# How far the Scalar engine's adjacency-sign stage runs ahead of the Vector engine's code stage in the main pipeline

A Trainium2 kernel in raw Bass, reviewed for correctness before it was run.

## The reference

~~~python
import numpy as np
import jax
import jax.numpy as jnp
def _softmax(x, axis=-1):
    return jax.nn.softmax(x, axis=axis)
def _gelu(x):
    return jax.nn.gelu(x, approximate=True)
def _silu(x):
    return jax.nn.silu(x)
def _sigmoid(x):
    return jax.nn.sigmoid(x)
def _layernorm(x, axis=-1, eps=1e-05):
    m = jnp.mean(x, axis=axis, keepdims=True)
    v = jnp.var(x, axis=axis, keepdims=True)
    return (x - m) / jnp.sqrt(v + eps)
def _scatter_add(tgt, idx, src, axis=0):
    return tgt.at[idx].add(src)
def _segment_sum(src, seg, n):
    return jax.ops.segment_sum(src, seg, n)
kernel_name = 'mk_adj_preln_d1_adj_r2_d8f14c'
def setup_inputs(seed: int=0):
    np.random.seed(seed)
    _w = jnp.asarray
    def _rec_inputs():
        import jax
        import jax.numpy as jnp
        _gk = jax.random.key(seed)
        x = -0.0005207 + 1.001 * jax.random.normal(jax.random.fold_in(_gk, 1), (4096, 128), jnp.float32)
        _a = jax.random.bernoulli(jax.random.fold_in(_gk, 2), 0.000488281, (4096, 4096))
        _a = jnp.logical_or(_a, jnp.swapaxes(_a, -1, -2))
        _a = jnp.logical_or(_a, jnp.eye(4096, dtype=bool))
        adj = _a.astype(jnp.int32)
        return (x, adj)
    x, adj = _rec_inputs()
    def _L0_gnn_setup():
        import jax, jax.numpy as jnp
        import numpy as np
        N = 4096
        D_IN = 128
        D_OUT = 128
        NEG_INF = -9000000000000000.0
        key = jax.random.key(seed)
        k1, k2, k3, k4 = jax.random.split(key, 4)
        node_features = jax.random.normal(k1, (N, D_IN), dtype=jnp.float32)
        adjacency_matrix = jax.random.randint(k2, (N, N), 0, 2, dtype=jnp.int32)
        W = jax.random.normal(k3, (D_OUT, D_IN), dtype=jnp.float32) / np.sqrt(D_IN)
        b_W = jnp.zeros((D_OUT,), dtype=jnp.float32)
        a_vec = jax.random.normal(k4, (2 * D_OUT,), dtype=jnp.float32) / np.sqrt(2 * D_OUT)
        b_a = jnp.zeros((1,), dtype=jnp.float32)
        return {'node_features': node_features, 'adjacency_matrix': adjacency_matrix, 'W': W, 'b_W': b_W, 'a_vec': a_vec, 'b_a': b_a}
    _L0_gnn_all = _L0_gnn_setup()
    _L0_gnn_in = {k: v for k, v in _L0_gnn_all.items() if k in ('W', 'b_W', 'a_vec', 'b_a')}
    del _L0_gnn_all
    return {'x': x, 'adj': adj, 'L0_gnn_W': _L0_gnn_in['W'], 'L0_gnn_b_W': _L0_gnn_in['b_W'], 'L0_gnn_a_vec': _L0_gnn_in['a_vec'], 'L0_gnn_b_a': _L0_gnn_in['b_a']}
def reference(x, adj, L0_gnn_W, L0_gnn_b_W, L0_gnn_a_vec, L0_gnn_b_a):
    import jax
    import jax.numpy as jnp
    def _L0_gnn_ref(node_features, adjacency_matrix, W, b_W, a_vec, b_a):
        import jax, jax.numpy as jnp
        import numpy as np
        N = 4096
        D_IN = 128
        D_OUT = 128
        NEG_INF = -9000000000000000.0
        h = node_features @ W.T + b_W
        a1, a2 = (a_vec[:D_OUT], a_vec[D_OUT:])
        e = (h @ a1)[:, None] + (h @ a2)[None, :] + b_a[0]
        e = jnp.where(e > 0, e, 0.2 * e)
        scores = jnp.where(adjacency_matrix > 0, e, jnp.float32(NEG_INF))
        attention = jax.nn.softmax(scores, axis=1)
        h_prime = attention @ h
        return h_prime
    h = jnp.maximum(_layernorm(x, axis=-1), 0.0)
    x = x + _L0_gnn_ref(h, adj, L0_gnn_W, L0_gnn_b_W, L0_gnn_a_vec, L0_gnn_b_a)
    return x
_drawn_inputs = setup_inputs
def setup_inputs(seed=0):
    import zlib
    import numpy as np
    out = dict(_drawn_inputs(seed))
    spreads = {'L0_gnn_b_W': (0.0, 0.1)}
    factors = {}
    for name, (base, spread) in spreads.items():
        noise = np.random.default_rng([zlib.crc32(name.encode()), seed]).standard_normal(out[name].shape)
        drawn = base * np.exp(spread * noise) if base else spread * noise
        out[name] = jnp.asarray(drawn.astype(out[name].dtype))
    for name, factor in factors.items():
        out[name] = (out[name] * factor).astype(out[name].dtype)
    return out
~~~

## The kernel before

This version passed the check below.

~~~python
import math
from contextlib import ExitStack
import concourse.bass as bass
from concourse import mybir
P = 128
ALU = mybir.AluOpType
ACT = mybir.ActivationFunctionType
F32 = mybir.dt.float32
I32 = mybir.dt.int32
BF16 = mybir.dt.bfloat16
F16 = mybir.dt.float16
AX_X = mybir.AxisListType.X
AX_XY = mybir.AxisListType.XY
RMAX = bass.bass_isa.ReduceOp.max
LN_EPS = 1e-5
SLOPE = 0.2
NEG_INF = -9e15
LOW_SCALE = 2048.0
SHIFT = 11 * math.log(2.0)
SHIFT_MAX = 2.75
SPREAD_MAX = 12.0
def gat_layer_kernel(nc, x, adj, W, b_W, a_vec, b_a, out):
    N, DIN = x.shape
    DOUT = W.shape[0]
    assert DIN == P and DOUT == P and N % P == 0
    NT = N // P
    NF = DOUT + 1
    BT = 8
    BC = BT * P
    NB = N // BC
    QC = N // 2
    PER = 2
    NIT = NT // PER
    LEAD = 2
    AHEAD = 3
    CT = 4
    NCH = NT // CT
    STEPS = 8
    with ExitStack() as ctx:
        def sb(name, shape, dt):
            return ctx.enter_context(nc.sbuf_tensor(name, shape, dt))
        def sem(name):
            return ctx.enter_context(nc.semaphore(name))
        adj_sb = sb("adj_sb", [P, 2 * PER, QC], I32)
        sgn = sb("sgn", [P, PER, N], BF16)
        code = sb("code", [P, PER, N], BF16)
        t_row = sb("t_row", [P, N], F32)
        ct = sb("ct", [P, 4, BC], F16)
        dt_ = sb("dt_", [P, 4, BC], F16)
        U = sb("U", [P, NT, 2 * NF], F16)
        V = sb("V", [P, NT, 2 * NF], F16)
        H = sb("H", [P, NT, NF], F32)
        x_sb = sb("x_sb", [P, NT, DIN], F32)
        Z = sb("Z", [P, NT, NF], F32)
        hT = sb("hT", [P, CT * P * 2], F32)
        fin = sb("fin", [P, PER, 2, 2 * NF], F32)
        mix = sb("mix", [P, PER, 3, DOUT], F32)
        Wn = sb("Wn", [P, DIN], F32)
        WT = sb("WT", [P, DOUT + 2], F32)
        a_sb = sb("a_sb", [P, 2], F32)
        b_col = sb("b_col", [P, 1], F32)
        b_row = sb("b_row", [P, DOUT], F32)
        ba_row = sb("ba_row", [P, 1], F32)
        ident = sb("ident", [P, P], F32)
        identb = sb("identb", [P, P], BF16)
        ones = sb("ones", [P, P], F32)
        wa2 = sb("wa2", [P, P], F32)
        bbc = sb("bbc", [P, P], F32)
        stats = sb("stats", [P, NT, 6], F32)
        mv = sb("mv", [P, NT, 2], F32)
        rstd = sb("rstd", [P, 2, NT], F32)
        cc = sb("cc", [P, 2], F32)
        scol = sb("scol", [P, NT], F32)
        negs = sb("negs", [P, NT], F32)
        tcol = sb("tcol", [P, NT], F32)
        zz = sb("zz", [P, 4, NT], F32)
        ab = sb("ab", [P, 2, NT], F32)
        ew = sb("ew", [P, 4, NT], F32)
        tmx = sb("tmx", [P, 2, NCH], F32)
        tt = sb("tt", [P, 10], F32)
        gg = sb("gg", [P, 8], F32)
        den = sb("den", [P, NT], F32)
        rg = sb("rg", [P, NT], F32)
        low_unit = sb("low_unit", [P, DOUT], F32)
        rden = sb("rden", [P, NT], F32)
        bad = sb("bad", [P, NT + 4], F32)
        flag = sb("flag", [P, 1], I32)
        c_half = sb("c_half", [P, 1], F32)
        c_one = sb("c_one", [P, 1], F32)
        c_eps = sb("c_eps", [P, 1], F32)
        uf = sb("uf", [P, 2, CT, NF], F32)
        wsq = uf[:, 0, 0, 0:DIN]
        vf = sb("vf", [P, 2, CT, NF], F32)
        vd = sb("vd", [P, 2, CT, NF], F32)
        tx = sb("tx", [P, 3], F32)
        warm = sb("warm", [P, 1], F32)
        ps_t = ctx.enter_context(nc.psum_tensor("ps_t", [P, 4, 512], F32))
        ps_a = ctx.enter_context(nc.psum_tensor("ps_a", [P, 4, 512], F32))
        def tbank(i):
            return ps_t[:, i, :].bitcast(BF16)
        s_adj = [sem(f"s_adj{i}") for i in range(2 * PER)]
        s_x = [sem(f"s_x{i}") for i in range(NCH // 2)]
        s_w = sem("s_w")
        s_cst = sem("s_cst")
        s_bbc = sem("s_bbc")
        s_wsq = sem("s_wsq")
        s_wT = sem("s_wT")
        s_wTs = sem("s_wTs")
        s_wa = sem("s_wa")
        s_was = sem("s_was")
        s_dve = sem("s_dve")
        s_act = sem("s_act")
        s_pl = sem("s_pl")
        s_g = sem("s_g")
        s_var = sem("s_var")
        s_std = sem("s_std")
        s_xn = sem("s_xn")
        s_xT = sem("s_xT")
        s_hT = sem("s_hT")
        s_h = sem("s_h")
        s_hs = sem("s_hs")
        s_tr = sem("s_tr")
        s_z = sem("s_z")
        s_ew = sem("s_ew")
        u_low = sem("u_low")
        v_scaled = sem("v_scaled")
        v_high = sem("v_high")
        v_left = sem("v_left")
        v_low = sem("v_low")
        s_b = sem("s_b")
        s_R = sem("s_R")
        s_s = sem("s_s")
        s_gate = sem("s_gate")
        s_st = sem("s_st")
        s_hd = sem("s_hd")
        s_tp = sem("s_tp")
        s_neg = sem("s_neg")
        s_ab = sem("s_ab")
        s_idb = sem("s_idb")
        s_xb = sem("s_xb")
        sgn_ready = sem("sgn_ready")
        code_ready = sem("code_ready")
        tp_ready = sem("tp_ready")
        d_ready = sem("d_ready")
        c_ready = sem("c_ready")
        mm_done = sem("mm_done")
        fin_a = sem("fin_a")
        fin_b = sem("fin_b")
        s_den = sem("s_den")
        s_rden = sem("s_rden")
        s_rg = sem("s_rg")
        p_low = sem("p_low")
        p_sum = sem("p_sum")
        p_att = sem("p_att")
        res_ready = sem("res_ready")
        s_out = sem("s_out")
        s_bad = sem("s_bad")
        s_flag = sem("s_flag")
        g_adj = sem("g_adj")
        g_dve = sem("g_dve")
        g_sc = sem("g_sc")
        g_exp = sem("g_exp")
        g_tp = sem("g_tp")
        g_ev = sem("g_ev")
        g_mm = sem("g_mm")
        g_res = sem("g_res")
        g_out = sem("g_out")
        adj_t = adj.rearrange("(g p) n -> p g n", p=P)
        x_t = x.rearrange("(g p) d -> p g d", p=P)
        out_t = out.rearrange("(g p) d -> p g d", p=P)
        def chained(eng, s):
            count = [0]
            def step(ins):
                count[0] += 1
                ins.then_inc(s, 1)
                eng.wait_ge(s, count[0])
            return step
        with nc.Block() as block:
            def rounds(eng, body, first=1):
                for it in range(first):
                    body(it)
                with eng.Fori(first, NIT - 1) as it:
                    body(it)
                body(NIT - 1)
            def past(eng, s, it, per, value):
                if isinstance(it, int):
                    if per * it + value > 0:
                        eng.wait_ge(s, per * it + value)
                else:
                    eng.wait_ge(s, it * per + value)
            def last_round(it):
                return isinstance(it, int) and it == NIT - 1
            def hooked(step, before):
                def body(it):
                    for n in range(PER * NB):
                        if isinstance(it, int) and it == 0 and n in before:
                            before[n]()
                        step(it, n)
                return body
            def finish_step(k, stage):
                return NB * (k + 1) + LEAD + stage
            def finishes(it, n, stages, finish):
                for k in range(PER):
                    for stage in stages:
                        back, at = divmod(finish_step(k, stage), PER * NB)
                        if at == n and not (isinstance(it, int) and it < back):
                            finish(it - back, k, stage)
            def finishes_after(stages, finish):
                for k in range(PER):
                    for stage in stages:
                        if finish_step(k, stage) >= PER * NB:
                            finish(NIT - 1, k, stage)
            @block.sync
            def _(sp):
                def load_x(c):
                    r = slice(2 * c * CT, 2 * (c + 1) * CT)
                    sp.dma_start(x_sb[:, r, :], x_t[:, r, :]).then_inc(s_x[c], 16)
                load_x(0)
                sp.dma_start(Wn[:], W).then_inc(s_w, 16)
                for k in range(2):
                    sp.dma_start(a_sb[:, k:k + 1], a_vec[k * P:(k + 1) * P].rearrange("(p a) -> p a", a=1)
                                 ).then_inc(s_w, 16)
                sp.dma_start(b_col[:], b_W.rearrange("(p a) -> p a", a=1)).then_inc(s_w, 16)
                for c in range(1, NCH // 2):
                    load_x(c)
                sp.dma_start(ba_row[:], b_a.rearrange("(a n) -> a n", a=1).to_broadcast([P, 1])).then_inc(s_b, 16)
                sp.dma_start(b_row[:], b_W.rearrange("(a n) -> a n", a=1).to_broadcast([P, DOUT])).then_inc(s_b, 16)
                for h in range(2 * PER):
                    sp.dma_start(adj_sb[:, h, :],
                                 adj_t[:, h // 2, (h % 2) * QC:(h % 2 + 1) * QC]).then_inc(s_adj[h], 16)
                def load(it):
                    tile = [sp.snap(it * PER + k) if not isinstance(it, int) else it * PER + k for k in range(PER)]
                    for h in range(2 * PER):
                        past(sp, sgn_ready, it, 2 * PER, h + 1 - 2 * PER)
                        sp.dma_start(adj_sb[:, h:h + 1, :],
                                     adj_t[:, bass.ds(tile[h // 2], 1), (h % 2) * QC:(h % 2 + 1) * QC]
                                     ).then_inc(s_adj[h], 16)
                def store(it):
                    first = it * PER if isinstance(it, int) else sp.snap(it * PER)
                    past(sp, res_ready, it, PER, PER)
                    sp.dma_start(out_t[:, bass.ds(first, PER), :],
                                 Z[:, bass.ds(first, PER), 0:DOUT]).then_inc(s_out, 16)
                load(1)
                with sp.Fori(2, NIT) as it:
                    load(it)
                    store(it - 2)
                store(NIT - 2)
                store(NIT - 1)
                sp.wait_ge(s_out, 16 * NIT)
            @block.scalar
            def _(act):
                def signs(it, h):
                    past(act, s_adj[h], it, 16, 16)
                    past(act, code_ready, it, PER * NB, 2 * h + 2 - PER * NB)
                    nc.scalar.activation(sgn[:, h // 2, (h % 2) * QC:(h % 2 + 1) * QC], adj_sb[:, h, :], ACT.Sign,
                                         bias=c_half[:, 0:1]).then_inc(sgn_ready, 1)
                def c_part(it, n):
                    past(act, d_ready, it, PER * NB, n + 1)
                    past(act, mm_done, it, PER * NB, n + 1 - 4)
                    nc.scalar.activation(ct[:, n % 4, :], tbank(n % 4), ACT.Relu,
                                         bias=c_one[:, 0:1]).then_inc(c_ready, 1)
                def finish(it, k, stage):
                    past(act, mm_done, it, PER * NB, NB * (k + 1))
                    past(act, res_ready, it, PER, k + 1 - PER)
                    nc.scalar.activation(fin[:, k, 0, :], ps_a[:, 2 * k, 0:2 * NF], ACT.Copy,
                                         scale=ab[:, 0, bass.ds(it * PER + k, 1)]).then_inc(fin_a, 1)
                def relu_chunk(c):
                    act.wait_ge(s_xT, c + 1)
                    if c >= 2:
                        act.wait_ge(s_h, c - 1)
                    nc.scalar.activation(hT[:, (c % 2) * 512:(c % 2) * 512 + 512], ps_t[:, c % 2, :],
                                         ACT.Relu).then_inc(s_hT, 1)
                def take_chunk(c):
                    act.wait_ge(s_h, c + 1)
                    nc.scalar.activation(t_row[:, c * 512:(c + 1) * 512], ps_t[:, 2 + c % 2, :],
                                         ACT.Identity, bias=cc[:, 1:2]).then_inc(s_tr, 1)
                    act.wait_ge(s_st, c + 1)
                    k = 2 * (c % 2)
                    nc.scalar.activation(
                        H[:, c * CT:(c + 1) * CT, 0:DOUT].rearrange("p (k a) n -> p k a n", k=2),
                        ps_a[:, k:k + 2, 0:2 * (DOUT + 2)].rearrange("p k (a n) -> p k a n", a=2)[:, :, :, 0:DOUT],
                        ACT.Copy).then_inc(s_hs, 1)
                def high(c):
                    act.wait_ge(v_scaled, c + 1)
                    nc.scalar.activation(V[:, c * CT:(c + 1) * CT, 0:NF], vf[:, c % 2], ACT.Copy).then_inc(v_high, 1)
                def low(c):
                    act.wait_ge(v_left, c + 1)
                    nc.scalar.activation(V[:, c * CT:(c + 1) * CT, NF:2 * NF], vd[:, c % 2], ACT.Copy,
                                         scale=LOW_SCALE).then_inc(v_low, 1)
                def std(q):
                    r = slice(2 * CT * q, 2 * CT * (q + 1))
                    act.wait_ge(s_var, q + 1)
                    nc.scalar.activation(rstd[:, 0, r], mv[:, r, 1], ACT.Sqrt, bias=c_eps[:, 0:1]).then_inc(s_std, 1)
                def weights(q):
                    r = slice(2 * CT * q, 2 * CT * (q + 1))
                    if q == 0:
                        act.wait_ge(s_R, 1)
                    act.wait_ge(s_st, 2 * q + 2)
                    nc.scalar.activation(ew[:, 0, r], tcol[:, r], ACT.Exp, bias=tt[:, 2:3]).then_inc(s_ew, 1)
                    nc.scalar.activation(ew[:, 1, r], tcol[:, r], ACT.Exp, bias=tt[:, 3:4],
                                         scale=SLOPE).then_inc(s_ew, 1)
                def row_factors():
                    act.wait_ge(s_z, 2)
                    nc.scalar.activation(ab[:, 0, :], zz[:, 1, :], ACT.Exp)
                    nc.scalar.activation(ab[:, 1, :], zz[:, 3, :], ACT.Exp).then_inc(s_ab, 1)
                act.wait_ge(s_cst, 1)
                std(0)
                act.wait_ge(s_wsq, 1)
                nc.scalar.activation(gg[:, 1:2], gg[:, 0:1], ACT.Sqrt).then_inc(s_wsq, 1)
                relu_chunk(0)
                act.wait_ge(s_was, 3)
                after = {
                    2: [(high, 0)],
                    3: [(weights, 1), (high, 1), (low, 0)],
                    4: [(lambda h: signs(0, h), 0), (high, 2), (low, 1)],
                    5: [(weights, 2), (high, 3), (low, 2)],
                    6: [(lambda h: signs(0, h), 1), (high, 4), (low, 3)],
                    7: [(weights, 3), (lambda h: signs(0, h), 2)],
                }
                for c in range(NCH):
                    if c == 0:
                        std(1)
                    if c + 1 < NCH:
                        relu_chunk(c + 1)
                    take_chunk(c)
                    if c < 2:
                        std(c + 2)
                    if c == 1:
                        weights(0)
                    for piece, at in after.get(c, []):
                        piece(at)
                def split_v(*pieces):
                    for kind, c in pieces:
                        kind(c)
                before = {
                    0: lambda: split_v((high, 5), (low, 4)),
                    1: lambda: split_v((high, 6), (low, 5)),
                    2: lambda: split_v((high, 7), (low, 6), (low, 7)),
                    3: row_factors,
                }
                def step(it, n):
                    if n % 2 == 0:
                        h = n // 2 + AHEAD
                        if h < 2 * PER:
                            signs(it, h)
                        elif not last_round(it):
                            signs(it + 1, h - 2 * PER)
                    c_part(it, n)
                    finishes(it, n, [0], finish)
                rounds(act, hooked(step, before), first=2)
                finishes_after([0], finish)
            @block.vector
            def _(dve):
                step_ = chained(dve, s_dve)
                def codes(it, n):
                    past(dve, sgn_ready, it, 2 * PER, n // 2 + 1)
                    past(dve, tp_ready, it, PER * NB, n + 1 - PER * NB)
                    r = slice((n % NB) * BC, (n % NB + 1) * BC)
                    nc.vector.scalar_tensor_tensor(code[:, n // NB, r], t_row[:, r],
                                                   negs[:, bass.ds(it * PER + n // NB, 1)],
                                                   sgn[:, n // NB, r], ALU.is_gt, ALU.add).then_inc(code_ready, 1)
                def d_part(it, n):
                    past(dve, tp_ready, it, PER * NB, n + 1)
                    past(dve, mm_done, it, PER * NB, n + 1 - 4)
                    nc.vector.tensor_scalar(dt_[:, n % 4, :], tbank(n % 4), 1.0, None,
                                            ALU.is_equal).then_inc(d_ready, 1)
                def finish(it, k, stage):
                    g = bass.ds(it * PER + k, 1)
                    if stage == 1:
                        past(dve, fin_a, it, PER, k + 1)
                        nc.vector.scalar_tensor_tensor(fin[:, k, 1, :], ps_a[:, 2 * k + 1, 0:2 * NF],
                                                       ab[:, 1, g], fin[:, k, 0, :],
                                                       ALU.mult, ALU.add).then_inc(fin_b, 1)
                    elif stage == 2:
                        past(dve, fin_b, it, PER, k + 1)
                        nc.vector.scalar_tensor_tensor(den[:, g], fin[:, k, 1, 2 * NF - 1:2 * NF], 1.0 / LOW_SCALE,
                                                       fin[:, k, 1, DOUT:NF], ALU.mult, ALU.add).then_inc(s_den, 1)
                    elif stage == 3:
                        past(dve, s_den, it, PER, k + 1)
                        nc.vector.reciprocal(rden[:, g], den[:, g]).then_inc(s_rden, 1)
                    else:
                        past(dve, s_rden, it, PER, k + 1)
                        nc.vector.tensor_scalar(rg[:, g], rden[:, g], gg[:, 3:4], None,
                                                ALU.mult).then_inc(s_rg, 1)
                def statistics(q):
                    dve.wait_ge(s_x[q], 16)
                    for g in range(2 * CT * q, 2 * CT * (q + 1)):
                        last = nc.vector.bn_stats(stats[:, g, :], x_sb[:, g, :])
                    step_(last)
                    for g in range(2 * CT * q, 2 * CT * (q + 1)):
                        last = nc.vector.bn_aggr(mv[:, g, :], stats[:, g, :])
                    last.then_inc(s_var, 1)
                def inverse(q):
                    r = slice(2 * CT * q, 2 * CT * (q + 1))
                    dve.wait_ge(s_std, q + 1)
                    step_(nc.vector.reciprocal(rstd[:, 1, r], rstd[:, 0, r]))
                def normalise(c):
                    for g in range(c * CT, (c + 1) * CT):
                        last = nc.vector.tensor_scalar(Z[:, g, 0:DIN], x_sb[:, g, :], mv[:, g, 0:1],
                                                       rstd[:, 1, g:g + 1], ALU.subtract, ALU.mult)
                    last.then_inc(s_xn, 1)
                def s_and_t(c):
                    k = 2 * (c % 2)
                    r = slice(c * CT, (c + 1) * CT)
                    v = ps_a[:, k:k + 2, 0:2 * (DOUT + 2)].rearrange("p k (a n) -> p k a n", a=2)
                    dve.wait_ge(s_h, c + 1)
                    nc.vector.tensor_scalar(scol[:, r].rearrange("p (k a) -> p k a", k=2), v[:, :, :, DOUT],
                                            cc[:, 0:1], None, ALU.add).then_inc(s_s, 1)
                    nc.vector.tensor_scalar(tcol[:, r].rearrange("p (k a) -> p k a", k=2), v[:, :, :, DOUT + 1],
                                            cc[:, 1:2], None, ALU.add).then_inc(s_st, 1)
                    dve.wait_ge(s_s, c + 1)
                    nc.vector.tensor_scalar(negs[:, r], scol[:, r], -1.0, None, ALU.mult).then_inc(s_neg, 1)
                def split_u(c):
                    r = slice(c * CT, (c + 1) * CT)
                    dve.wait_ge(s_ew, 2 * (c // 2) + 2)
                    dve.wait_ge(s_hs, c + 1)
                    step_(nc.vector.tensor_tensor(uf[:, 0], H[:, r, :],
                                                  ew[:, 0, r].to_broadcast([P, CT, NF]), ALU.mult))
                    step_(nc.vector.tensor_copy(U[:, r, 0:NF], uf[:, 0]))
                    if c >= 1:
                        dve.wait_ge(u_low, c)
                    step_(nc.vector.tensor_tensor(uf[:, 1], uf[:, 0], U[:, r, 0:NF], ALU.subtract))
                    nc.vector.tensor_scalar(U[:, r, NF:2 * NF], uf[:, 1], LOW_SCALE, None, ALU.mult).then_inc(u_low, 1)
                statistics(0)
                dve.wait_ge(s_w, 64)
                step_(nc.vector.tensor_tensor(wsq, Wn[:], Wn[:], ALU.mult))
                nc.vector.tensor_reduce(gg[:, 0:1], wsq, AX_X, ALU.add).then_inc(s_wsq, 1)
                dve.wait_ge(s_cst, 1)
                nc.vector.tensor_scalar(bbc[:], ones[:], b_col[:, 0:1], None, ALU.mult).then_inc(s_bbc, 1)
                nc.vector.tensor_scalar(H[:, :, DOUT], ones[:, 0:NT], 1.0, None, ALU.mult).then_inc(s_hd, 1)
                inverse(0)
                normalise(0)
                dve.wait_ge(s_wsq, 2)
                nc.vector.tensor_scalar(gg[:, 2:3], gg[:, 1:2], 1.01 * float(DIN) ** 0.5, 1e-30,
                                        ALU.mult, ALU.max).then_inc(s_g, 1)
                normalise(1)
                dve.wait_ge(s_g, 2)
                step_(nc.vector.reciprocal(gg[:, 6:7], gg[:, 3:4]))
                dve.wait_ge(s_wT, 1)
                nc.vector.tensor_scalar(WT[:, 0:DOUT], ps_a[:, 0, 0:DOUT], gg[:, 6:7], None, ALU.mult).then_inc(s_wTs, 1)
                dve.wait_ge(s_wa, 1)
                nc.vector.tensor_copy(WT[:, DOUT:DOUT + 2], ps_a[:, 1, 0:2]).then_inc(s_was, 1)
                nc.vector.tensor_scalar(wa2[:], ones[:], ps_a[:, 1, 1:2], None, ALU.mult).then_inc(s_was, 1)
                step_(nc.vector.tensor_copy(cc[:], ps_a[:, 2, 0:2]))
                dve.wait_ge(s_b, 32)
                nc.vector.tensor_tensor(cc[:, 0:1], cc[:, 0:1], ba_row[:], ALU.add).then_inc(s_was, 1)
                dve.wait_ge(s_was, 3)
                def scale_point():
                    dve.wait_ge(s_tp, 2)
                    nc.vector.tensor_scalar(tt[:, 2:3], tx[:, 0:1], -1.0, SHIFT, ALU.mult, ALU.add)
                    nc.vector.tensor_scalar(tt[:, 3:4], tx[:, 0:1], -SLOPE, SHIFT, ALU.mult, ALU.add).then_inc(s_R, 1)
                def batch_codes(n):
                    dve.wait_ge(s_neg, 1)
                    dve.wait_ge(s_tr, 2 * n + 2)
                    codes(0, n)
                def first_maximum():
                    dve.wait_ge(s_st, 1)
                    nc.vector.tensor_reduce(tt[:, 0:1], tcol[:, 0:CT], AX_X, ALU.max).then_inc(s_tp, 1)
                def rest(q):
                    statistics(q)
                    inverse(q)
                def both(c):
                    normalise(c)
                    normalise(c + 1)
                rest(1)
                both(2)
                s_and_t(0)
                first_maximum()
                statistics(2)
                s_and_t(1)
                scale_point()
                inverse(2)
                both(4)
                statistics(3)
                s_and_t(2)
                inverse(3)
                both(6)
                split_u(0)
                s_and_t(3)
                split_u(1)
                s_and_t(4)
                split_u(2)
                s_and_t(5)
                split_u(3)
                batch_codes(0)
                s_and_t(6)
                split_u(4)
                batch_codes(1)
                s_and_t(7)
                split_u(5)
                dve.wait_ge(s_st, NCH)
                nc.vector.tensor_reduce(tt[:, 4:5], tcol[:], AX_X, ALU.max)
                nc.vector.tensor_reduce(tt[:, 5:6], tcol[:], AX_X, ALU.min, negate=True).then_inc(s_tp, 1)
                dve.wait_ge(s_neg, NCH)
                dve.wait_ge(s_tr, NCH)
                def row_exponents():
                    dve.wait_ge(s_tp, 4)
                    step_(nc.vector.tensor_tensor(tt[:, 6:7], tx[:, 1:2], tx[:, 0:1], ALU.subtract))
                    nc.vector.tensor_scalar(tt[:, 7:8], tt[:, 6:7], SLOPE, None, ALU.mult)
                    nc.vector.tensor_tensor(tt[:, 8:9], tx[:, 1:2], tx[:, 2:3], ALU.add)
                    nc.vector.tensor_scalar(zz[:, 0, :], scol[:], tx[:, 1:2], 1.0 - SLOPE, ALU.add, ALU.mult)
                    step_(nc.vector.tensor_scalar(zz[:, 2, :], scol[:], tx[:, 1:2], SLOPE - 1.0, ALU.add, ALU.mult))
                    nc.vector.tensor_scalar(zz[:, 1, :], zz[:, 0, :], 0.0, tt[:, 6:7], ALU.min,
                                            ALU.subtract).then_inc(s_z, 1)
                    nc.vector.tensor_scalar(zz[:, 3, :], zz[:, 2, :], 0.0, tt[:, 7:8], ALU.min,
                                            ALU.subtract).then_inc(s_z, 1)
                    nc.vector.tensor_scalar(bad[:, NT:NT + 1], tt[:, 8:9], SPREAD_MAX, -1.0, ALU.is_le, ALU.mult)
                    nc.vector.tensor_scalar(bad[:, NT + 1:NT + 2], tt[:, 6:7], SHIFT_MAX, -1.0, ALU.is_le,
                                            ALU.mult).then_inc(s_gate, 1)
                def step(it, n):
                    if n + LEAD < PER * NB:
                        codes(it, n + LEAD)
                    elif not last_round(it):
                        codes(it + 1, n + LEAD - PER * NB)
                    d_part(it, n)
                    finishes(it, n, [1, 2, 3, 4], finish)
                before = {1: lambda: split_u(6), 2: lambda: (split_u(7), row_exponents())}
                rounds(dve, hooked(step, before))
                finishes_after([1, 2, 3, 4], finish)
                dve.wait_ge(s_den, NT)
                dve.wait_ge(s_gate, 1)
                nc.vector.tensor_scalar(bad[:, 0:NT], den[:], 0.0, -1.0, ALU.is_gt, ALU.mult).then_inc(s_bad, 1)
                dve.wait_ge(s_bad, 1)
                nc.vector.tensor_reduce(bad[:, NT + 2:NT + 3], bad[:, 0:NT + 2], AX_X, ALU.max).then_inc(s_bad, 1)
                dve.wait_ge(s_bad, 3)
                nc.vector.tensor_scalar(flag[:], bad[:, NT + 3:NT + 4], 1.0, None, ALU.add).then_inc(s_flag, 1)
            @block.gpsimd
            def _(pool):
                step = chained(pool, s_pl)
                nc.gpsimd.memset(ones[:], 1.0)
                nc.gpsimd.memset(c_half[:], -0.5)
                nc.gpsimd.memset(c_one[:], -1.0)
                nc.gpsimd.memset(c_eps[:], LN_EPS)
                step(nc.gpsimd.memset(ident[:], 0.0))
                nc.gpsimd.affine_select(out=ident[:], in_=ident[:], compare_op=ALU.not_equal, fill=1.0,
                                        base=0, pattern=[[-1, P]], channel_multiplier=1).then_inc(s_cst, 1)
                pool.wait_ge(s_cst, 1)
                nc.gpsimd.tensor_copy(identb[:], ident[:]).then_inc(s_idb, 1)
                nc.gpsimd.memset(low_unit[:], 1.0 / LOW_SCALE).then_inc(s_idb, 1)
                pool.wait_ge(s_g, 1)
                nc.gpsimd.partition_all_reduce(gg[:, 3:4], gg[:, 2:3], P, RMAX).then_inc(s_g, 1)
                pool.wait_ge(s_tp, 1)
                nc.gpsimd.partition_all_reduce(tx[:, 0:1], tt[:, 0:1], P, RMAX).then_inc(s_tp, 1)
                def scale_v(c):
                    r = slice(c * CT, (c + 1) * CT)
                    pool.wait_ge(s_ew, 2 * (c // 2) + 2)
                    pool.wait_ge(s_hs, c + 1)
                    if c >= 2:
                        pool.wait_ge(v_left, c - 1)
                    nc.gpsimd.tensor_tensor(vf[:, c % 2], H[:, r, :],
                                            ew[:, 1, r].to_broadcast([P, CT, NF]), ALU.mult).then_inc(v_scaled, 1)
                def left_v(c):
                    pool.wait_ge(v_high, c + 1)
                    if c >= 2:
                        pool.wait_ge(v_low, c - 1)
                    nc.gpsimd.tensor_tensor(vd[:, c % 2], vf[:, c % 2], V[:, c * CT:(c + 1) * CT, 0:NF],
                                            ALU.subtract).then_inc(v_left, 1)
                pool.wait_ge(s_hd, 1)
                scale_v(0)
                for c in range(NCH):
                    if c + 1 < NCH:
                        scale_v(c + 1)
                    left_v(c)
                pool.wait_ge(s_tp, 3)
                nc.gpsimd.partition_all_reduce(tx[:, 1:3], tt[:, 4:6], P, RMAX).then_inc(s_tp, 1)
                pool.wait_ge(s_xn, NCH)
                pool.wait_ge(s_b, 32)
                for q in range(NCH // 2):
                    r = slice(2 * CT * q, 2 * CT * (q + 1))
                    nc.gpsimd.tensor_tensor(x_sb[:, r, :], x_sb[:, r, :],
                                            b_row[:].rearrange("p (a n) -> p a n", a=1).to_broadcast([P, 2 * CT, DIN]),
                                            ALU.add).then_inc(s_xb, 1)
                pool.wait_ge(s_idb, 2)
                pool.wait_ge(s_xb, NCH // 2)
                with pool.Fori(0, NIT) as it:
                    for k in range(PER):
                        g = bass.ds(it * PER + k, 1)
                        pool.wait_ge(fin_b, it * PER + k + 1)
                        nc.gpsimd.tensor_tensor(mix[:, k, 0, :], fin[:, k, 1, NF:2 * NF - 1], low_unit[:],
                                                ALU.mult).then_inc(p_low, 1)
                        pool.wait_ge(p_low, it * PER + k + 1)
                        nc.gpsimd.tensor_tensor(mix[:, k, 1, :], mix[:, k, 0, :],
                                                fin[:, k, 1, 0:DOUT], ALU.add).then_inc(p_sum, 1)
                        pool.wait_ge(p_sum, it * PER + k + 1)
                        pool.wait_ge(s_rg, it * PER + k + 1)
                        nc.gpsimd.tensor_tensor(mix[:, k, 2, :], mix[:, k, 1, :],
                                                rg[:, g].to_broadcast([P, DOUT]), ALU.mult).then_inc(p_att, 1)
                        pool.wait_ge(p_att, it * PER + k + 1)
                        nc.gpsimd.tensor_tensor(Z[:, g, 0:DOUT], mix[:, k, 2:3, :], x_sb[:, g, :],
                                                ALU.add).then_inc(res_ready, 1)
                pool.wait_ge(s_bad, 2)
                nc.gpsimd.partition_all_reduce(bad[:, NT + 3:NT + 4], bad[:, NT + 2:NT + 3], P,
                                               RMAX).then_inc(s_bad, 1)
            @block.tensor
            def _(pe):
                def transposes(it, n):
                    past(pe, code_ready, it, PER * NB, n + 1)
                    past(pe, c_ready, it, PER * NB, n + 1 - 4)
                    for j in range(BT):
                        col = (n % NB) * BC + j * P
                        ins = nc.tensor.transpose(tbank(n % 4)[:, j * P:(j + 1) * P],
                                                  code[:, n // NB, col:col + P], identb[:])
                    ins.then_inc(tp_ready, 1)
                def products(it, n):
                    k = n // NB
                    past(pe, c_ready, it, PER * NB, n + 1)
                    if isinstance(it, int) and it == 0 and n < NB:
                        pe.wait_ge(u_low, 2 * n + 2)
                        pe.wait_ge(v_low, 2 * n + 2)
                    if n % NB == 0:
                        past(pe, fin_b, it, PER, k + 1 - PER)
                    for j in range(BT):
                        jt = (n % NB) * BT + j
                        for m, (part, data) in enumerate(((ct, U), (dt_, V))):
                            ins = nc.tensor.matmul(ps_a[:, 2 * k + m, 0:2 * NF], part[:, n % 4, j * P:(j + 1) * P],
                                                   data[:, jt, :], start=(jt == 0), stop=(jt == NT - 1))
                    ins.then_inc(mm_done, 1)
                pe.wait_ge(s_cst, 1)
                pe.wait_ge(s_w, 64)
                nc.tensor.transpose(ps_a[:, 0, 0:P], Wn[:], ident[:]).then_inc(s_wT, 1)
                pe.wait_ge(s_bbc, 1)
                nc.tensor.matmul(ps_a[:, 1, 0:2], Wn[:], a_sb[:], start=True, stop=True)
                nc.tensor.matmul(ps_a[:, 2, 0:2], bbc[:], a_sb[:], start=True, stop=True).then_inc(s_wa, 1)
                def turn_chunk(c):
                    pe.wait_ge(s_xn, c + 1)
                    if c >= 2:
                        pe.wait_ge(s_hT, c - 1)
                    for j in range(CT):
                        last = nc.tensor.transpose(ps_t[:, c % 2, j * P:(j + 1) * P],
                                                   Z[:, c * CT + j, 0:DIN], ident[:])
                    last.then_inc(s_xT, 1)
                turn_chunk(0)
                pe.wait_ge(s_was, 3)
                pe.wait_ge(s_wTs, 1)
                for c in range(NCH):
                    if c + 1 < NCH:
                        turn_chunk(c + 1)
                    pe.wait_ge(s_hT, c + 1)
                    if c >= 2:
                        pe.wait_ge(s_hs, c - 1)
                        pe.wait_ge(s_tr, c - 1)
                    h = hT[:, (c % 2) * 512:(c % 2) * 512 + 512]
                    for j in range(CT):
                        at = (j % 2) * (DOUT + 2)
                        nc.tensor.matmul(ps_a[:, 2 * (c % 2) + j // 2, at:at + DOUT + 2],
                                         h[:, j * P:(j + 1) * P], WT[:], start=(j % 2 == 0), stop=(j % 2 == 1),
                                         skip_group_check=True)
                    nc.tensor.matmul(ps_t[:, 2 + c % 2, :], wa2[:], h, start=True, stop=True).then_inc(s_h, 1)
                pe.wait_ge(s_idb, 2)
                pe.wait_ge(s_tr, NCH)
                pe.wait_ge(s_hs, NCH)
                def step(it, n):
                    if n + LEAD < PER * NB:
                        transposes(it, n + LEAD)
                    elif not last_round(it):
                        transposes(it + 1, n + LEAD - PER * NB)
                    products(it, n)
                for n in range(LEAD):
                    transposes(0, n)
                rounds(pe, hooked(step, {}))
        with nc.Block() as block:
            halves = [adj_sb[:, 0:2, :].rearrange("p a n -> p (a n)"),
                      adj_sb[:, 2:4, :].rearrange("p a n -> p (a n)").bitcast(F32),
                      sgn[:, :, :].rearrange("p a n -> p (a n)").bitcast(F32)]
            conn, score, keep = halves
            pT = hT
            acc = ps_a[:, 0, 0:NF]
            def needed(eng):
                return eng.value_load(flag[0:1, 0:1], min_val=0, max_val=1)
            @block.gpsimd
            def _(pool):
                with pool.If(needed(pool) > 0):
                    with pool.Fori(0, NT) as g:
                        pool.dma_start(conn, adj_t[:, bass.ds(g, 1), :]).then_inc(g_adj, 16)
                        pool.wait_ge(g_res, g + 1)
                        pool.dma_start(out_t[:, bass.ds(g, 1), :], Z[:, bass.ds(g, 1), 0:DOUT]).then_inc(g_out, 16)
                        pool.wait_ge(g_out, g * 16 + 16)
            @block.vector
            def _(dve):
                with dve.If(needed(dve) > 0):
                    with dve.Fori(0, NT) as g:
                        g1 = bass.ds(g, 1)
                        done = [0]
                        def step(ins):
                            done[0] += 1
                            ins.then_inc(g_dve, 1)
                            dve.wait_ge(g_dve, g * STEPS + done[0])
                        dve.wait_ge(g_adj, g * 16 + 16)
                        step(nc.vector.tensor_scalar(score, t_row[:], scol[:, g1], None, ALU.add))
                        step(nc.vector.scalar_tensor_tensor(score, score, SLOPE, score, ALU.mult, ALU.max))
                        step(nc.vector.tensor_scalar(keep, conn, 0.0, None, ALU.is_gt))
                        step(nc.vector.tensor_tensor(score, score, keep, ALU.mult))
                        step(nc.vector.tensor_scalar(keep, keep, -1.0, -NEG_INF, ALU.add, ALU.mult))
                        step(nc.vector.tensor_tensor(score, score, keep, ALU.add))
                        nc.vector.tensor_reduce(tt[:, 9:10], score, AX_X, ALU.max, negate=True).then_inc(g_sc, 1)
                        dve.wait_ge(g_mm, g * (NT // 4) + NT // 4)
                        step(nc.vector.reciprocal(rden[:, g1], den[:, g1]))
                        step(nc.vector.tensor_scalar(rg[:, g1], rden[:, g1], gg[:, 3:4], None, ALU.mult))
                        nc.vector.scalar_tensor_tensor(Z[:, g1, 0:DOUT], ps_a[:, 0:1, 0:DOUT], rg[:, g1],
                                                       x_sb[:, g1, :], ALU.mult, ALU.add).then_inc(g_res, 1)
                        assert done[0] == STEPS
            @block.scalar
            def _(act):
                with act.If(needed(act) > 0):
                    with act.Fori(0, NT) as g:
                        act.wait_ge(g_sc, g + 1)
                        nc.scalar.activation(keep, score, ACT.Exp, bias=tt[:, 9:10],
                                             accum_out=den[:, bass.ds(g, 1)]).then_inc(g_exp, 1)
                        for q in range(NT // 4):
                            act.wait_ge(g_tp, g * (NT // 4) + q + 1)
                            nc.scalar.activation(pT[:, 0:512], ps_t[:, 0, :], ACT.Copy).then_inc(g_ev, 1)
                            act.wait_ge(g_mm, g * (NT // 4) + q + 1)
            @block.tensor
            def _(pe):
                with pe.If(needed(pe) > 0):
                    with pe.Fori(0, NT) as g:
                        pe.wait_ge(g_exp, g + 1)
                        for q in range(NT // 4):
                            for j in range(4):
                                ins = nc.tensor.transpose(ps_t[:, 0, j * P:(j + 1) * P],
                                                          keep[:, (4 * q + j) * P:(4 * q + j + 1) * P], ident[:])
                            ins.then_inc(g_tp, 1)
                            pe.wait_ge(g_ev, g * (NT // 4) + q + 1)
                            for j in range(4):
                                jt = 4 * q + j
                                ins = nc.tensor.matmul(acc[:, 0:DOUT], pT[:, j * P:(j + 1) * P], H[:, jt, 0:DOUT],
                                                       start=(jt == 0), stop=(jt == NT - 1))
                            ins.then_inc(g_mm, 1)
                        pe.wait_ge(g_res, g + 1)
_INS = ["x", "adj", "L0_gnn_W", "L0_gnn_b_W", "L0_gnn_a_vec", "L0_gnn_b_a"]
def kernel(**inputs):
    import numpy as np
    import concourse.bacc as bacc
    from concourse.bass_utils import run_bass_kernel_spmd
    nc = bacc.Bacc("TRN2", target_bir_lowering=False, num_devices=1)
    arrays, args = {}, []
    for name in _INS:
        a = np.ascontiguousarray(inputs[name])
        arrays[f"in_{name}"] = a
        args.append(nc.dram_tensor(f"in_{name}", a.shape, mybir.dt.from_np(a.dtype), kind="ExternalInput").ap())
    out = nc.dram_tensor("out", arrays["in_x"].shape, mybir.dt.float32, kind="ExternalOutput").ap()
    gat_layer_kernel(nc, *args, out)
    r = run_bass_kernel_spmd(nc, [arrays], core_ids=[0])
    return r.results[0]["out"]
~~~

## The change

The main loop turns each adjacency half-row block into signs on the Scalar engine, and the Vector engine combines those signs with the score comparison into codes. The change raises the distance between the two stages from three half blocks to four, a whole round of `2 * PER`. Each ACT step then prepares signs for the next round only, so the Vector engine should find its signs ready more often and the adjacency loads should overlap better.

~~~diff
--- before.py
+++ after.py
@@ -31,9 +31,9 @@
     QC = N // 2
     PER = 2
     NIT = NT // PER
     LEAD = 2
-    AHEAD = 3
+    AHEAD = 4
     CT = 4
     NCH = NT // CT
     STEPS = 8
     with ExitStack() as ctx:
~~~

## The check

The check is the build for the chip, then a run in the instruction-level simulator with its race detector on. The run must end, and the outputs must be finite and agree with the reference within bounds. The ways it can end:

A. it passes
B. a data race: two accesses to the same memory (SBUF, PSUM or DRAM) that nothing orders, a PSUM bank conflict among them
C. a semaphore race: a wait that different increments can meet, or an increment or clear that is not ordered with a wait and can change what the wait sees
D. deadlock or hang: instructions wait on each other for ever, whether the build finds the cycle, the simulator stops, or the run times out
E. NaN or inf turns up in an output or on the way
F. wrong values: finite, but they differ from the reference by more than the check allows
G. a read of memory that was never written or still holds another tile's data, or an access out of bounds
H. the build refuses the kernel: no space, an operand or instruction that the hardware rules do not allow, or a check of the builder such as low-precision accumulation
I. the chip stops the program with an error

## The review, before the run

The constants are N = 4096, NT = 32, PER = 2, NIT = 16, BC = 1024, NB = 4 and QC = 2048. A round has eight steps and four sign halves. `AHEAD` is used in one place, `h = n // 2 + AHEAD`, and the warm-up that fills the lead is written by hand in `after`.

**Coverage of sign halves (least trusted place).** The warm-up issues `signs(0, 0)` at chunk 4, `signs(0, 1)` at chunk 6 and `signs(0, 2)` at chunk 7. With a lead of 3, step (0, 0) gave h = 3 and issued `signs(0, 3)`. With a lead of 4, the even steps give h = 4, 5, 6, 7, so `if h < 2 * PER` is never true. Round 0 therefore issues `signs(1, 0..3)`. Nothing in `before` or `after` supplies `signs(0, 3)`, so that half is never computed.

**adj_sb[:, 3, :].** The prologue DMA fills it and increments `s_adj[3]`. `load(1)` for h = 3 refills it after `past(sp, sgn_ready, it, 2 * PER, h + 1 - 2 * PER)`, which is `sgn_ready >= 4`.
- The fourth increment used to be `signs(0, 3)`, which had waited for `s_adj[3] >= 16`. It is now `signs(1, 0)`, which waits for `s_adj[0] >= 32` and `code_ready >= 2`.
- Nobody waits on `s_adj[3]` for the first DMA into slot 3 before the second DMA writes the same bytes. Both are issued from SP, but the Trainium skill's DMA page says DMAs on one queue are not ordered without the completion semaphore.
- This is likely an unordered write after write. It is reached as soon as ACT finishes step (0, 0)'s sign, before DVE comes to the missing half.
- The kernel waits even on same-engine reuse, such as `dve.wait_ge(u_low, c)`. That suggests the detector does not take issue order as completion.

**sgn[:, 1, 2048:4096].** `codes(0, 6)` runs in DVE step (0, 4) and waits for `sgn_ready >= 4`. `signs(1, 0)` meets that wait. The operand `sgn[:, 1, 2048:3072]` has never been written, so the simulator supplies NaN and `ALU.add` carries it into `code`. This is a second fault, later in time.

**Total of sgn_ready.** There are 3 warm-up increments plus 4 in each of rounds 0 to 14, which makes 63. The last round issues none. `codes(15, 6)` needs 4·15 + 4 = 64, so DVE would stop for ever in step (15, 4), and PE, ACT, Pool and SP behind it. This is a third fault, at the end of the run.

**Middle rounds.** The count stays one short.
- `codes(it, 6)` is released by `signs(it+1, 0)`, which follows `signs(it, 3)` in ACT order, so the data is right but late.
- `load(2, 3)` needs 8, reached by `signs(2, 0)`, after `signs(1, 3)` has consumed the slot.
- `signs(3, 0)` in step (2, 0) needs `load(3, 0)`, which follows `store(0)`. That store needs `res_ready >= 2`, produced after DVE step (1, 6), which needs only `sgn_ready >= 9` from step (1, 2). There is no cycle here.

**sgn overwrite.** `signs(1, h)` waits for `code_ready >= 2h + 2`, which covers both codes reading that half. This is safe.

**s_adj[3] counting.** `signs(1, 3)` waits for 32, which needs both DMAs in full. No partial count can meet it.

**Unchanged and safe.** The `tbank`, `ct`, `dt_` and `ps_a` handshakes (`tp_ready`, `d_ready`, `c_ready`, `mm_done`, `fin_b`) do not depend on `AHEAD`. Shapes, dtypes and space are the same, so the build should accept the kernel.

The version cannot pass. The open question is which symptom is reported first. The unordered refill of slot 3 comes first in time, then the unwritten signs, then the hang.

A 0%, B 47%, C 2%, D 18%, E 15%, F 1%, G 16%, H 1%, I 0%.

Forecast: B.

## The result

The version read memory that it had not written, or went out of bounds.

~~~text
RuntimeError: Attempt to read data for sbuf tensor sgn (id: 7) accessed memory that's uninitialized
~~~

## The repair

A later version passed the same check. Against the failing version:

~~~diff
--- before.py
+++ after.py
@@ -32,7 +32,7 @@
     PER = 2
     NIT = NT // PER
     LEAD = 2
-    AHEAD = 4
+    AHEAD = 3
     CT = 4
     NCH = NT // CT
     STEPS = 8
@@ -188,6 +188,14 @@
                         eng.wait_ge(s, per * it + value)
                 else:
                     eng.wait_ge(s, it * per + value)
+            def place(it, n):
+                return (n % PER, n // PER) if isinstance(it, int) and it == 0 else divmod(n, NB)
+            def step_of(it, k, b):
+                return PER * b + k if isinstance(it, int) and it == 0 else NB * k + b
+            def half_place(it, o):
+                return (o % PER, o // PER) if isinstance(it, int) and it == 0 else divmod(o, 2)
+            def half_order(it, k, half):
+                return PER * half + k if isinstance(it, int) and it == 0 else 2 * k + half
             def last_round(it):
                 return isinstance(it, int) and it == NIT - 1
             def hooked(step, before):
@@ -197,18 +205,20 @@
                             before[n]()
                         step(it, n)
                 return body
-            def finish_step(k, stage):
-                return NB * (k + 1) + LEAD + stage
+            def finish_step(it, k, stage):
+                return step_of(it, k, NB - 1) + 1 + LEAD + stage
             def finishes(it, n, stages, finish):
-                for k in range(PER):
-                    for stage in stages:
-                        back, at = divmod(finish_step(k, stage), PER * NB)
-                        if at == n and not (isinstance(it, int) and it < back):
-                            finish(it - back, k, stage)
+                for back in (1, 0):
+                    if isinstance(it, int) and it < back:
+                        continue
+                    for k in range(PER):
+                        for stage in stages:
+                            if finish_step(it - back, k, stage) == back * PER * NB + n:
+                                finish(it - back, k, stage)
             def finishes_after(stages, finish):
                 for k in range(PER):
                     for stage in stages:
-                        if finish_step(k, stage) >= PER * NB:
+                        if finish_step(NIT - 1, k, stage) >= PER * NB:
                             finish(NIT - 1, k, stage)
             @block.sync
             def _(sp):
@@ -225,13 +235,14 @@
                     load_x(c)
                 sp.dma_start(ba_row[:], b_a.rearrange("(a n) -> a n", a=1).to_broadcast([P, 1])).then_inc(s_b, 16)
                 sp.dma_start(b_row[:], b_W.rearrange("(a n) -> a n", a=1).to_broadcast([P, DOUT])).then_inc(s_b, 16)
-                for h in range(2 * PER):
-                    sp.dma_start(adj_sb[:, h, :],
-                                 adj_t[:, h // 2, (h % 2) * QC:(h % 2 + 1) * QC]).then_inc(s_adj[h], 16)
+                for o in range(2 * PER):
+                    k, half = half_place(0, o)
+                    sp.dma_start(adj_sb[:, 2 * k + half, :],
+                                 adj_t[:, k, half * QC:(half + 1) * QC]).then_inc(s_adj[2 * k + half], 16)
                 def load(it):
                     tile = [sp.snap(it * PER + k) if not isinstance(it, int) else it * PER + k for k in range(PER)]
                     for h in range(2 * PER):
-                        past(sp, sgn_ready, it, 2 * PER, h + 1 - 2 * PER)
+                        past(sp, sgn_ready, it, 2 * PER, half_order(it - 1, h // 2, h % 2) + 1 - 2 * PER)
                         sp.dma_start(adj_sb[:, h:h + 1, :],
                                      adj_t[:, bass.ds(tile[h // 2], 1), (h % 2) * QC:(h % 2 + 1) * QC]
                                      ).then_inc(s_adj[h], 16)
@@ -249,10 +260,12 @@
                 sp.wait_ge(s_out, 16 * NIT)
             @block.scalar
             def _(act):
-                def signs(it, h):
-                    past(act, s_adj[h], it, 16, 16)
-                    past(act, code_ready, it, PER * NB, 2 * h + 2 - PER * NB)
-                    nc.scalar.activation(sgn[:, h // 2, (h % 2) * QC:(h % 2 + 1) * QC], adj_sb[:, h, :], ACT.Sign,
+                def signs(it, o):
+                    k, half = half_place(it, o)
+                    past(act, s_adj[2 * k + half], it, 16, 16)
+                    if not (isinstance(it, int) and it == 0):
+                        past(act, code_ready, it, PER * NB, step_of(it - 1, k, 2 * half + 1) + 1 - PER * NB)
+                    nc.scalar.activation(sgn[:, k, half * QC:(half + 1) * QC], adj_sb[:, 2 * k + half, :], ACT.Sign,
                                          bias=c_half[:, 0:1]).then_inc(sgn_ready, 1)
                 def c_part(it, n):
                     past(act, d_ready, it, PER * NB, n + 1)
@@ -260,7 +273,7 @@
                     nc.scalar.activation(ct[:, n % 4, :], tbank(n % 4), ACT.Relu,
                                          bias=c_one[:, 0:1]).then_inc(c_ready, 1)
                 def finish(it, k, stage):
-                    past(act, mm_done, it, PER * NB, NB * (k + 1))
+                    past(act, mm_done, it, PER * NB, step_of(it, k, NB - 1) + 1)
                     past(act, res_ready, it, PER, k + 1 - PER)
                     nc.scalar.activation(fin[:, k, 0, :], ps_a[:, 2 * k, 0:2 * NF], ACT.Copy,
                                          scale=ab[:, 0, bass.ds(it * PER + k, 1)]).then_inc(fin_a, 1)
@@ -310,12 +323,13 @@
                 relu_chunk(0)
                 act.wait_ge(s_was, 3)
                 after = {
+                    0: [(lambda o: signs(0, o), 0)],
                     2: [(high, 0)],
-                    3: [(weights, 1), (high, 1), (low, 0)],
-                    4: [(lambda h: signs(0, h), 0), (high, 2), (low, 1)],
-                    5: [(weights, 2), (high, 3), (low, 2)],
-                    6: [(lambda h: signs(0, h), 1), (high, 4), (low, 3)],
-                    7: [(weights, 3), (lambda h: signs(0, h), 2)],
+                    3: [(weights, 1), (low, 0), (high, 1)],
+                    4: [(low, 1)],
+                    5: [(weights, 2), (high, 2)],
+                    6: [(lambda o: signs(0, o), 1), (low, 2), (high, 3)],
+                    7: [(weights, 3), (low, 3)],
                 }
                 for c in range(NCH):
                     if c == 0:
@@ -333,10 +347,12 @@
                     for kind, c in pieces:
                         kind(c)
                 before = {
-                    0: lambda: split_v((high, 5), (low, 4)),
-                    1: lambda: split_v((high, 6), (low, 5)),
-                    2: lambda: split_v((high, 7), (low, 6), (low, 7)),
-                    3: row_factors,
+                    0: lambda: signs(0, 2),
+                    1: lambda: split_v((high, 4), (low, 4)),
+                    2: lambda: split_v((high, 5), (low, 5)),
+                    3: lambda: split_v((high, 6), (low, 6)),
+                    4: lambda: split_v((high, 7), (low, 7)),
+                    5: row_factors,
                 }
                 def step(it, n):
                     if n % 2 == 0:
@@ -353,12 +369,14 @@
             def _(dve):
                 step_ = chained(dve, s_dve)
                 def codes(it, n):
-                    past(dve, sgn_ready, it, 2 * PER, n // 2 + 1)
-                    past(dve, tp_ready, it, PER * NB, n + 1 - PER * NB)
-                    r = slice((n % NB) * BC, (n % NB + 1) * BC)
-                    nc.vector.scalar_tensor_tensor(code[:, n // NB, r], t_row[:, r],
-                                                   negs[:, bass.ds(it * PER + n // NB, 1)],
-                                                   sgn[:, n // NB, r], ALU.is_gt, ALU.add).then_inc(code_ready, 1)
+                    k, b = place(it, n)
+                    past(dve, sgn_ready, it, 2 * PER, half_order(it, k, b // 2) + 1)
+                    if not (isinstance(it, int) and it == 0):
+                        past(dve, tp_ready, it, PER * NB, step_of(it - 1, k, b) + 1 - PER * NB)
+                    r = slice(b * BC, (b + 1) * BC)
+                    nc.vector.scalar_tensor_tensor(code[:, k, r], t_row[:, r],
+                                                   negs[:, bass.ds(it * PER + k, 1)],
+                                                   sgn[:, k, r], ALU.is_gt, ALU.add).then_inc(code_ready, 1)
                 def d_part(it, n):
                     past(dve, tp_ready, it, PER * NB, n + 1)
                     past(dve, mm_done, it, PER * NB, n + 1 - 4)
@@ -451,7 +469,7 @@
                     nc.vector.tensor_scalar(tt[:, 3:4], tx[:, 0:1], -SLOPE, SHIFT, ALU.mult, ALU.add).then_inc(s_R, 1)
                 def batch_codes(n):
                     dve.wait_ge(s_neg, 1)
-                    dve.wait_ge(s_tr, 2 * n + 2)
+                    dve.wait_ge(s_tr, 2 * place(0, n)[1] + 2)
                     codes(0, n)
                 def first_maximum():
                     dve.wait_ge(s_st, 1)
@@ -475,19 +493,15 @@
                 s_and_t(2)
                 inverse(3)
                 both(6)
+                s_and_t(3)
                 split_u(0)
-                s_and_t(3)
+                s_and_t(4)
                 split_u(1)
-                s_and_t(4)
-                split_u(2)
                 s_and_t(5)
-                split_u(3)
                 batch_codes(0)
                 s_and_t(6)
-                split_u(4)
                 batch_codes(1)
                 s_and_t(7)
-                split_u(5)
                 dve.wait_ge(s_st, NCH)
                 nc.vector.tensor_reduce(tt[:, 4:5], tcol[:], AX_X, ALU.max)
                 nc.vector.tensor_reduce(tt[:, 5:6], tcol[:], AX_X, ALU.min, negate=True).then_inc(s_tp, 1)
@@ -514,8 +528,10 @@
                         codes(it + 1, n + LEAD - PER * NB)
                     d_part(it, n)
                     finishes(it, n, [1, 2, 3, 4], finish)
-                before = {1: lambda: split_u(6), 2: lambda: (split_u(7), row_exponents())}
-                rounds(dve, hooked(step, before))
+                before = {1: lambda: split_u(2), 2: lambda: split_u(3), 3: lambda: split_u(4),
+                          4: lambda: split_u(5), 5: lambda: split_u(6), 6: lambda: split_u(7),
+                          7: row_exponents}
+                rounds(dve, hooked(step, before), first=2)
                 finishes_after([1, 2, 3, 4], finish)
                 dve.wait_ge(s_den, NT)
                 dve.wait_ge(s_gate, 1)
@@ -596,21 +612,22 @@
                 def transposes(it, n):
                     past(pe, code_ready, it, PER * NB, n + 1)
                     past(pe, c_ready, it, PER * NB, n + 1 - 4)
+                    k, b = place(it, n)
                     for j in range(BT):
-                        col = (n % NB) * BC + j * P
+                        col = b * BC + j * P
                         ins = nc.tensor.transpose(tbank(n % 4)[:, j * P:(j + 1) * P],
-                                                  code[:, n // NB, col:col + P], identb[:])
+                                                  code[:, k, col:col + P], identb[:])
                     ins.then_inc(tp_ready, 1)
                 def products(it, n):
-                    k = n // NB
+                    k, b = place(it, n)
                     past(pe, c_ready, it, PER * NB, n + 1)
-                    if isinstance(it, int) and it == 0 and n < NB:
-                        pe.wait_ge(u_low, 2 * n + 2)
-                        pe.wait_ge(v_low, 2 * n + 2)
-                    if n % NB == 0:
+                    if isinstance(it, int) and it == 0:
+                        pe.wait_ge(u_low, 2 * b + 2)
+                        pe.wait_ge(v_low, 2 * b + 2)
+                    if b == 0:
                         past(pe, fin_b, it, PER, k + 1 - PER)
                     for j in range(BT):
-                        jt = (n % NB) * BT + j
+                        jt = b * BT + j
                         for m, (part, data) in enumerate(((ct, U), (dt_, V))):
                             ins = nc.tensor.matmul(ps_a[:, 2 * k + m, 0:2 * NF], part[:, n % 4, j * P:(j + 1) * P],
                                                    data[:, jt, :], start=(jt == 0), stop=(jt == NT - 1))
~~~

## Which parts matter

Each of these was run through the same check:

- only the part of the repair at lines 35 to 191 (from `AHEAD = 4`) of the failing version: passed the check

## Why

**The fault.** `AHEAD` is used once, in the ACT step: `h = n // 2 + AHEAD`. If `h < 2 * PER`, that is h < 4, the step issues `signs(it, h)`. Otherwise, except in the last round, it issues `signs(it + 1, h - 2 * PER)`.

The warm-up table `after` is written by hand for a lead of three. It issues `signs(0, 0)`, `signs(0, 1)` and `signs(0, 2)`, and no other sign half. With `AHEAD = 3`, step (0, 0) gave h = 3 and supplied the last half. With `AHEAD = 4`, the even steps give h = 4, 5, 6, 7. The first branch is dead and round 0 issues only `signs(1, 0)` to `signs(1, 3)`. `signs(0, 3)` is issued nowhere, so `sgn[:, 1, 2048:4096]` is not written before its first use.

**How the read comes about.**
- DVE reaches `codes(0, 6)` in step (0, 4). It reads row tile 6 // 4 = 1 and columns 2048 to 3071, which lie in the missing half.
- Its guard is `past(dve, sgn_ready, it, 2 * PER, n // 2 + 1)`, here `sgn_ready >= 4`.
- The three warm-up increments leave the count at 3. The fourth comes from `signs(1, 0)` in ACT step (0, 0), which wrote another half. The wait counts increments and cannot tell which half an increment stands for.
- The first writer of the half is `signs(1, 3)`. It waits for `code_ready >= 8`, so it comes after `codes(0, 7)`. No timing can put a write before the read.

The simulator therefore stops with a read of `sgn` that "accessed memory that's uninitialized". The message names the tensor but not the instruction. `codes(0, 6)` follows from the code as the first such reader.

**Further damage behind the stop (not run).** ACT would increment `sgn_ready` 3 + 15 · 4 = 63 times. `codes(15, 6)` waits for 4 · 15 + 4 = 64, which nobody supplies. Also, the second DMA into `adj_sb[:, 3, :]` waits for `sgn_ready >= 4`. That no longer implies that anyone has waited for the first DMA's `s_adj[3]`, but it does imply `s_adj[0] >= 32`, the full count of a later DMA on the same queue, so this need not be damage.

**The repair.** The run of parts decides. Lines 35 to 191 alone pass the check. That part sets `AHEAD = 3` and adds `place`, `step_of`, `half_place` and `half_order`. With the rest left out nothing calls these four helpers, so the constant is the whole cure.

It is a real cure. Step (0, 0) issues `signs(0, 3)` again, and the fourth increment once more means the fourth half. The total becomes 3 + 1 + 15 · 4 = 64. `signs(0, 3)` waits for `s_adj[3] >= 16` before it releases the refill of slot 3.

The rest of the diff is not needed to cure this fault. It interleaves the two row tiles in round 0, moves the warm-up `signs`, `split_u`, `high` and `low`, rewrites the wait values to match, and gives DVE a second peeled round.

A lead of four could also be kept by issuing `signs(0, 3)` in the warm-up, for example as one more entry at chunk 7 (not run).

**Not settled.** The run stopped without reporting the two DMAs into slot 3. It does not show whether the detector counts two DMAs from one issuing engine as ordered, or whether it would have reported them later.

## On a chip

Yes: by the code's arithmetic DVE would wait for ever for a `sgn_ready` of 64 when only 63 increments come, and the Trainium skill's page on debugging hangs lists unsatisfiable semaphore waits as a cause of hangs. Before that, the codes of row tile 1 for columns 2048 to 4095 would be built from whatever bytes `sgn` held. Neither was run on a chip.

## The review in hindsight

The review named the cause but chose another letter. It found that "Nothing in `before` or `after` supplies `signs(0, 3)`", named `codes(0, 6)`, its wait for 4 and the wrong increment that meets it. It gave B 47% and G 16%.

The step that went wrong is the ranking: "The unordered refill of slot 3 comes first in time". That assumed the detector flags two DMAs issued from SP into the same bytes, and that it stops the run there. For the detector's view the support offered was `dve.wait_ge(u_low, c)`, a wait between Vector instructions, which says nothing about how DMAs are judged. No line of the kernel shows that.

The second assumption was "so the simulator supplies NaN and `ALU.add` carries it into `code`", which put part of the weight for the read under E (15%). The tool refused the read itself.

The code did offer firmer ground for the read than for the race. `signs(1, 3)` waits for `code_ready >= 8`, so no order of events could fill the half before `codes(0, 6)`. The review did not work out that wait at the read, although it noted the general form under "sgn overwrite". That a read is unwritten in every order can be shown with no view on the race detector, though not which fault is reported first.

The count of 63 against 64 and the check of the middle rounds hold up.

## What to carry to other kernels

When a lead or prefetch distance changes, list by hand the items that the warm-up issues and the first item that the steady loop issues, and check that they meet with no gap. A counting semaphore does not notice a gap: the next producer's increment meets the wait, and the consumer reads a buffer nobody filled. Compare the total of increments with the largest value waited for in the last trip as well, since a missing item leaves it one short.
